# A change to a kernel

A Trainium2 kernel in Tile for eight cores. Each change is traced through the code before it is run; then its result is given, and at the end why.

## The inputs

From the reference program:

~~~python
kernel_name = 'mk_xattn_ffn_d1_seqx_r8_8928dd'
~~~

The reference program's inputs, by name, type and shape, before any split over the cores:

~~~text
x: bfloat16 [32, 128, 128]
ctx_2048: bfloat16 [32, 128, 256]
mask_BxS2_fk1: bfloat16 [32, 128]
L0_xattn_W_src: bfloat16 [256, 256]
L0_xattn_b_src: bfloat16 [256]
L0_xattn_W_tgt: bfloat16 [128, 128]
L0_xattn_b_tgt: bfloat16 [128]
L0_xattn_W_out: bfloat16 [128, 256]
L0_xattn_b_out: bfloat16 [128]
L0_ffn_gate_w: bfloat16 [8, 128]
L0_ffn_gate_b: bfloat16 [8]
L0_ffn_w0: bfloat16 [8, 256, 128]
L0_ffn_b0: bfloat16 [8, 256]
L0_ffn_w1: bfloat16 [8, 256, 128]
L0_ffn_b1: bfloat16 [8, 256]
L0_ffn_w2: bfloat16 [8, 128, 256]
L0_ffn_b2: bfloat16 [8, 128]
~~~

## The kernel

This version passes the check below.

~~~python
import contextlib
import concourse.bass as bass
import concourse.tile as tile
from concourse import mybir
from concourse.libnrt import (
    PhysicalAddress,
    get_dma_mask_from_physical,
    logical_to_physical_core_id,
)
from concourse.masks import make_identity
BF16 = mybir.dt.bfloat16
F16 = mybir.dt.float16
F32 = mybir.dt.float32
ACT = mybir.ActivationFunctionType
ALU = mybir.AluOpType
AX = mybir.AxisListType
CORES = ("core_a", "core_b", "hbm")
SHIFT = 3.5
LO, HI = 0.03125, 32768.0
NE = 8
WARM = 7
def input_shard_spec():
    return {
        "x": (CORES, None, None),
        "ctx_2048": (CORES, None, None),
        "mask_BxS2_fk1": (CORES, None),
        "L0_ffn_w0": (CORES, None, None),
        "L0_ffn_w1": (CORES, None, None),
        "L0_ffn_w2": (CORES, None, None),
        "L0_ffn_b0": (CORES, None),
        "L0_ffn_b1": (CORES, None),
    }
def kernel(tc, ins, outs):
    nc = tc.nc
    pe, dve, act, pool, sp = nc.tensor, nc.vector, nc.scalar, nc.gpsimd, nc.sync
    out = outs[0]
    x, ctxd, mask = ins["x"], ins["ctx_2048"], ins["mask_BxS2_fk1"]
    st = contextlib.ExitStack()
    with st:
        cst = st.enter_context(tc.sbuf_pool(name="cst", bufs=1))
        sb = st.enter_context(tc.sbuf_pool(name="sb", bufs=1))
        ps = st.enter_context(tc.psum_pool(name="ps", bufs=3))
        pss = st.enter_context(tc.psum_pool(name="pss", bufs=1))
        def psum(shape, dt=F32, name="pt"):
            return ps.tile(shape, dt, name=name, tag="pt")
        def bank(tag, shape, dt=F32):
            return pss.tile(shape, dt, name=tag, tag=tag)
        misc = bank("misc", [128, 512])
        wall = sb.tile([128, 8, 6, 128], F16, name="wall")
        bads = sb.tile([128, 8, 1], F32, name="bads")
        again = sb.tile([128, 8, 2, 256], BF16, name="again")
        every = sb.tile([128, 8, 2, 256], BF16, name="every")
        cc = st.enter_context(tc.collective(replica_groups=[list(range(8))], shared_outs=[wall[:], every[:], bads[:], again[:]], sems=6))
        blk = contextlib.ExitStack()
        blk.enter_context(tc.block(schedule_with_timeline_sim=True))
        marks = {}
        def mark(name, inst):
            marks[name] = inst
        def in_order(*names):
            for first, then in zip(names, names[1:]):
                tc.add_manual_dep(marks[then].ins, marks[first].ins.name, mybir.DependencyInfo(mybir.DependencyClass.NoSync, mybir.DependencyReason.DATA), reason="order")
        xs = sb.tile([128, 2, 2, 128], BF16, name="xs")
        ctx = sb.tile([128, 4, 256], BF16, name="ctx")
        wtgt = sb.tile([128, 128], BF16, name="wtgt")
        wsrc = sb.tile([128, 2, 256], BF16, name="wsrc")
        mskr = sb.tile([128, 512], BF16, name="mskr")
        mskb = mskr[:].rearrange("c (a o p j) -> c a o j p", a=2, o=1, j=2)
        bqp = sb.tile([128, 8, 32], BF16, name="bqp")
        w1n = sb.tile([128, 2, 128], BF16, name="w1n")
        w0n = sb.tile([128, 2, 128], BF16, name="w0n")
        w2n = sb.tile([128, 256], BF16, name="w2n")
        b1c = sb.tile([128, 2], BF16, name="b1c")
        b0c = sb.tile([128, 2], BF16, name="b0c")
        wout = sb.tile([128, 256], BF16, name="wout")
        bvc = sb.tile([128, 1], BF16, name="bvc")
        boutr = sb.tile([128, 128], BF16, name="boutr")
        gbb = sb.tile([128, 8], BF16, name="gbb")
        gws = sb.tile([8, 128], BF16, name="gws")
        b2s = sb.tile([8, 128], BF16, name="b2s")
        idf = cst.tile([128, 128], F32, name="idf")
        ones = cst.tile([128, 128], BF16, name="ones")
        ones2 = cst.tile([128, 512], BF16, name="ones2")
        shf = cst.tile([128, 1], F32, name="shf")
        eps = cst.tile([128, 1], F32, name="eps")
        mhalf = cst.tile([128, 4], F32, name="mhalf")
        sel = cst.tile([128, 2, 4, 32], BF16, name="sel")
        x2f = sb.tile([128, 2, 256], F16, name="x2f")
        scr = sb.tile([128, 2], F32, name="scr")
        sp.dma_start(out=xs[:].rearrange("p a j d -> p a (j d)"),
                     in_=x[:, :, :].rearrange("b t d -> (b t) d").rearrange("(a p j) d -> p a (j d)", a=2, j=2))
        sp.dma_start(out=wsrc[:], in_=ins["L0_xattn_W_src"][:, :].rearrange("(c o) i -> o c i", c=2))
        sp.dma_start(out=ctx[:], in_=ctxd[:, :, :].rearrange("b s i -> s b i"))
        make_identity(nc, idf[:])
        dve.memset(ones2[:], 1.0)
        dve.memset(ones[:], 1.0)
        dve.memset(shf[:], -SHIFT)
        dve.memset(eps[:], 1e-5)
        dve.memset(mhalf[:], -0.5)
        dve.memset(sel[:], 0.0)
        dve.memset(bqp[:], 0.0)
        dve.memset(boutr[:], 0.0)
        gwc = sb.tile([128, 128], F32, name="gwc")
        pool.memset(gwc[:], 0.0)
        for i in range(WARM):
            pe.matmul(misc[:], lhsT=ones2[:, 0:128], rhs=ones2[:], start=True, stop=True)
        sp.dma_start(out=wtgt[:], in_=ins["L0_xattn_W_tgt"][:, :])
        mflat = mask[:, :].rearrange("b t -> (b t)")
        sp.dma_start(out=mskr[:], in_=mflat.rearrange("(o n) -> o n", o=1).to_broadcast([128, 512]))
        with nc.allow_non_contiguous_dma(reason="small vectors"):
            sp.dma_start(out=bqp[0:1, :, 0:16], in_=ins["L0_xattn_b_tgt"][:].rearrange("(o h i) -> o h i", o=1, h=8))
            sp.dma_start(out=w1n[:], in_=ins["L0_ffn_w1"][0, :, :].rearrange("(p c) d -> p c d", c=2))
            sp.dma_start(out=w0n[:], in_=ins["L0_ffn_w0"][0, :, :].rearrange("(p c) d -> p c d", c=2))
            sp.dma_start(out=w2n[:], in_=ins["L0_ffn_w2"][0, :, :])
            pool.dma_start(out=b1c[:], in_=ins["L0_ffn_b1"][0, :].rearrange("(p c) -> p c", c=2))
            pool.dma_start(out=b0c[:], in_=ins["L0_ffn_b0"][0, :].rearrange("(p c) -> p c", c=2))
            sp.dma_start(out=wout[:], in_=ins["L0_xattn_W_out"][:, :])
            pool.dma_start(out=bvc[:], in_=ins["L0_xattn_b_src"][128:256].rearrange("(o c) -> o c", c=1))
            sp.dma_start(out=boutr[0:1, :], in_=ins["L0_xattn_b_out"][:].rearrange("(o c) -> o c", o=1))
            sp.dma_start(out=gws[:], in_=ins["L0_ffn_gate_w"][:, :])
            sp.dma_start(out=gbb[:], in_=ins["L0_ffn_gate_b"][:].rearrange("(o c) -> o c", o=1).to_broadcast([128, 8]))
            sp.dma_start(out=b2s[:], in_=ins["L0_ffn_b2"][:, :])
        act.activation(scr[:, 0:1], shf[:], ACT.Exp)
        dve.tensor_copy(sel[:, :, :, 0:16], idf[:].rearrange("p (g h i) -> p g h i", g=2, h=4))
        idb = cst.tile([128, 128], BF16, name="idb")
        dve.tensor_copy(idb[:], idf[:])
        idh = cst.tile([128, 128], F16, name="idh")
        dve.tensor_copy(idh[:], idf[:])
        idh2 = cst.tile([128, 128], F16, name="idh2")
        dve.tensor_scalar(out=idh2[:], in0=idf[:], scalar1=0.5, scalar2=None, op0=ALU.mult)
        def selw(g):
            return sel[:, g].rearrange("p h i -> p (h i)")
        mvs, rs = {}, {}
        def stats1(src, pref, j):
            if j == 0:
                mvs[pref] = sb.tile([128, 2, 2], F32, name=pref + "mv")
                rs[pref] = sb.tile([128, 2, 6], F32, name=pref + "bs")
            dve.bn_stats(rs[pref][:, j, :], src[:, j, :])
        def stats2(pref, root=False):
            bs, mv = rs[pref], mvs[pref]
            for j in range(2):
                dve.bn_aggr(mv[:, j, :], bs[:, j, :])
            ve = sb.tile([128, 2], F32, name=pref + "ve")
            if root:
                act.activation(ve[:], mv[:, :, 1], ACT.Sqrt, bias=eps[:, 0:1])
                r = rs[pref] = sb.tile([128, 2], F32, name=pref + "r")
                dve.reciprocal(r[:], ve[:])
                return
            dve.tensor_scalar(out=ve[:], in0=mv[:, :, 1], scalar1=1e-5, scalar2=None, op0=ALU.add)
            r = rs[pref] = sb.tile([128, 2], F32, name=pref + "r")
            pool.tensor_tensor(out=r[:], in0=ve[:], in1=mhalf[:, 0:2], op=ALU.pow)
        def stats(src, pref, root=False):
            for j in range(2):
                stats1(src, pref, j)
            stats2(pref, root)
        def normalize(eng, src, dst, pref):
            for j in range(2):
                eng.tensor_scalar(out=dst[:, j, :], in0=src[:, j, :], scalar1=mvs[pref][:, j, 0:1], scalar2=rs[pref][:, j:j + 1], op0=ALU.subtract, op1=ALU.mult)
        xn = sb.tile([128, 2, 2, 128], F32, name="xn")
        xh = sb.tile([128, 2, 2, 128], F16, name="xh")
        xl = sb.tile([128, 2, 2, 128], F16, name="xl")
        qT = sb.tile([128, 2, 2, 2, 128], F16, name="qT")
        kT = sb.tile([128, 2, 2, 2, 128], F16, name="kT")
        ctxT = sb.tile([128, 2, 2, 256], BF16, name="ctxT")
        wqT = sb.tile([128, 2, 128], BF16, name="wqT")
        wkT = sb.tile([128, 2, 2, 128], BF16, name="wkT")
        et = sb.tile([128, 2, 4, 2, 2, 128], F16, name="et")
        pxts, pscs = {}, {}
        def ctx_half(a):
            pct = psum([128, 2, 2, 128], BF16) if a else bank("psc1", [128, 2, 2, 128], BF16)
            for ic in range(2):
                for b in range(2):
                    pe.transpose(pct[:, ic, b, :], ctx[:, 2 * a + b, ic * 128:(ic + 1) * 128], idb[:])
            mark(f"ctx{a}", dve.tensor_tensor(out=ctxT[:, a], in0=pct[:].rearrange("p c b s -> p c (b s)"),
                                              in1=mskr[:, 256 * a:256 * a + 256].rearrange("p (c n) -> p c n", c=1).to_broadcast([128, 2, 256]), op=ALU.mult))
        def xt_half(a, eng):
            pxt = pxts[a] = (psum([128, 256])[:] if a else misc[:, 0:256]).rearrange("p (j n) -> p j n", j=2)
            for j in range(2):
                pe.transpose(pxt[:, j, :], xn[:, a, j, :], idf[:])
            mark(f"xh{a}", eng(xh[:, a], pxt))
        def xl_half(a):
            mark(f"xl{a}", dve.tensor_tensor(out=xl[:, a], in0=pxts[a], in1=xh[:, a], op=ALU.subtract))
        def q_half(a):
            pq = bank("psc0", [128, 2, 2, 128])
            for g in range(2):
                pe.matmul(pq[:, g], lhsT=wqT[:, g, :], rhs=xh[:, a], start=True, stop=False)
                pe.matmul(pq[:, g], lhsT=bqp[:, 4 * g:4 * g + 4, :].rearrange("o h i -> o (h i)"), rhs=ones2[:, 0:256], start=False, stop=True)
            mark(f"q{a}", dve.tensor_tensor(out=qT[:, a], in0=pq[:], in1=mskb[:, a].to_broadcast([128, 2, 2, 128]), op=ALU.mult))
        def k_half(a, eng):
            pk = psum([128, 2, 256]) if a else bank("psc3", [128, 2, 256])
            for g in range(2):
                for ic in range(2):
                    pe.matmul(pk[:, g, :], lhsT=wkT[:, ic, g, :], rhs=ctxT[:, a, ic, :], start=ic == 0, stop=ic == 1)
            mark(f"k{a}", eng(kT[:, a].rearrange("p g b s -> p g (b s)"), pk[:]))
        def score_half(a):
            psc = pscs[a] = [bank(f"psc{h}", [128, 2, 2, 128]) for h in range(4)]
            for b in range(2):
                for g in range(2):
                    for h in range(4):
                        pe.matmul(psc[h][:, b, g, :].rearrange("p (j t) -> p j t", j=2),
                                  lhsT=kT[32 * h:32 * h + 32, a, g, b, :],
                                  rhs=qT[32 * h:32 * h + 32, a, g, :, 64 * b:64 * b + 64],
                                  start=True, stop=True, skip_group_check=True)
        def exp_half(a):
            for h in range(4):
                act.activation(et[:, a, h].rearrange("p b g t -> p (b g t)"), pscs[a][h][:].rearrange("p b g t -> p (b g t)"), ACT.Exp, bias=shf[:, 0:1], scale=0.25)
        w1p = sb.tile([128, 2, 128], F16, name="w1p")
        w0p = sb.tile([128, 2, 128], F16, name="w0p")
        mine = sb.tile([128, 6, 128], F16, name="mine")
        def expert_fold(wp, wn, bc):
            for c in range(2):
                pool.tensor_tensor(out=wp[:, c, :], in0=wn[:, c, :], in1=wn[:, c, 127:128].to_broadcast([128, 128]), op=ALU.subtract)
            pool.tensor_copy(wp[:, :, 127], bc[:])
        def turn_w2():
            pw2 = psum([128, 2, 128], BF16)
            for c in range(2):
                pe.transpose(pw2[:, c, :], w2n[:].rearrange("p (h c) -> p c h", c=2)[:, c, :], idb[:])
            act.copy(mine[:, 4:6], pw2[:])
        def turn_w01():
            pw = psum([128, 4, 128], F16)
            for c in range(2):
                pe.transpose(pw[:, c, :], w1p[:, c, :], idh[:])
            for c in range(2):
                pe.transpose(pw[:, 2 + c, :], w0p[:, c, :], idh[:])
            mark("mine", dve.tensor_copy(mine[:, 0:4], pw[:]))
        wvT = sb.tile([128, 2, 128], BF16, name="wvT")
        ind = sb.tile([128, 4], F32, name="ind")
        va = sb.tile([128, 4, 8, 17], F16, name="va")
        bvb = sb.tile([128, 128], BF16, name="bvb")
        woT = sb.tile([128, 2, 128], BF16, name="woT")
        gwT = sb.tile([128, 8], F32, name="gwT")
        woF = sb.tile([128, 128], F32, name="woF")
        cv = sb.tile([128, 128], F32, name="cv")
        xb = sb.tile([128, 2, 2, 128], F32, name="xb")
        pind = misc[:, 256:260]
        def keep_mask():
            for b in range(4):
                pe.matmul(pind[:, b:b + 1], lhsT=mskr[:, b * 128:(b + 1) * 128], rhs=idb[:, 0:1], start=True, stop=True, skip_group_check=True)
            dve.tensor_scalar(out=ind[:], in0=pind, scalar1=0.0, scalar2=None, op0=ALU.not_equal)
            pool.tensor_copy(va[:, :, :, 16], ind[:].rearrange("p (b h) -> p b h", h=1).to_broadcast([128, 4, 8]))
        def value_weights():
            pwt = psum([128, 2, 128], BF16)
            for ic in range(2):
                pe.transpose(pwt[:, ic, :], wsrc[:, 1, ic * 128:(ic + 1) * 128], idb[:])
            act.copy(wvT[:], pwt[:])
        def values():
            pv = psum([128, 4, 128])
            for b in range(4):
                for ic in range(2):
                    pe.matmul(pv[:, b, :], lhsT=ctxT[:, b // 2, ic, 128 * (b % 2):128 * (b % 2) + 128], rhs=wvT[:, ic, :], start=ic == 0, stop=ic == 1)
            act.copy(va[:, :, :, 0:16], pv[:].rearrange("p b (h i) -> p b h i", h=8))
        def out_weights():
            pwt2 = psum([128, 2, 128], BF16)
            for ic in range(2):
                pe.transpose(pwt2[:, ic, :], wout[:, ic * 128:(ic + 1) * 128], idb[:])
            mark("woT", dve.tensor_copy(woT[:], pwt2[:]))
            pool.tensor_copy(woF[:], woT[:, 1, :])
        gsum = sb.tile([8, 1], F32, name="gsum")
        def gate_weights():
            mark("gsum", dve.reduce_sum(gsum[:], gws[:], axis=AX.X))
            dve.tensor_scalar(out=gsum[:], in0=gsum[:], scalar1=1.0 / 128, scalar2=None, op0=ALU.mult)
            dve.tensor_scalar(out=gwc[0:8, :], in0=gws[:], scalar1=gsum[:, 0:1], scalar2=None, op0=ALU.subtract)
            pgw = psum([128, 128])
            pe.transpose(pgw[:], gwc[:], idf[:])
            dve.tensor_copy(gwT[:], pgw[:, 0:8])
        def out_const():
            pcv = psum([128, 128])[:]
            pe.matmul(pcv, lhsT=bvb[:], rhs=woT[:, 1, :], start=True, stop=False, skip_group_check=True)
            pe.matmul(pcv, lhsT=ones[:], rhs=boutr[:], start=False, stop=True, skip_group_check=True)
            dve.tensor_copy(cv[:], pcv)
            for a in range(2):
                pool.tensor_tensor(out=xb[:, a], in0=xs[:, a], in1=cv[:].rearrange("p (j d) -> p j d", j=1).to_broadcast([128, 2, 128]), op=ALU.add)
        rd = sb.tile([128, 2, 2, 8], F32, name="rd")
        u = sb.tile([128, 2, 2, 128], F32, name="u")
        uT = sb.tile([128, 2, 2, 128], F32, name="uT")
        x1 = sb.tile([128, 2, 2, 128], F32, name="x1")
        n2 = sb.tile([128, 2, 2, 128], F16, name="n2")
        x2T = sb.tile([128, 2, 2, 128], F32, name="x2T")
        gT = sb.tile([8, 2, 2, 128], F16, name="gT")
        gb = sb.tile([128, 2, 8, 256], F16, name="gb")
        xg = sb.tile([128, 2, 8, 256], F16, name="xg")
        lgs, tops, s12s, ges, ths, ggs = {}, {}, {}, {}, {}, {}
        dm = sb.tile([128, 2, 2, 8], F32, name="dm")
        okc = sb.tile([128, 32], BF16, name="okc")
        cnt = sb.tile([128, 1], F32, name="cnt")
        bad = sb.tile([128, 1], F32, name="bad")
        anybad = sb.tile([128, 1], mybir.dt.int32, name="anybad")
        def safe_check():
            dve.tensor_scalar(out=okc[:], in0=dm[:].rearrange("p a b h -> p (a b h)"), scalar1=HI, scalar2=None, op0=ALU.is_le)
            pf = psum([128, 32])
            pe.matmul(pf[:], lhsT=ones[:], rhs=okc[:], start=True, stop=True)
            dve.reduce_sum(cnt[:], pf[:], axis=AX.X)
            dve.tensor_scalar(out=bad[:], in0=cnt[:], scalar1=4096.0, scalar2=None, op0=ALU.not_equal)
        neg = sb.tile([128, 512], F32, name="neg")
        sm = sb.tile([128, 4, 128], F32, name="sm")
        qs = sb.tile([128, 128], F16, name="qs")
        rmx = sb.tile([128, 4], F32, name="rmx")
        ets = sb.tile([128, 4, 128], F16, name="ets")
        def true_max_half(a):
            for b in range(2):
                for g in range(2):
                    ngb = neg[:, 128 * (2 * a + b):128 * (2 * a + b) + 128].rearrange("p (h s) -> p h s", h=1)
                    dve.tensor_copy(qs[:].rearrange("c (j t) -> c j t", j=2), qT[:, a, g, :, 64 * b:64 * b + 64])
                    for h in range(4):
                        pr = bank(f"psc{h}", [128, 128])
                        pe.matmul(pr[:].rearrange("p (h s) -> p h s", h=1), lhsT=qs[32 * h:32 * h + 32, :], rhs=kT[32 * h:32 * h + 32, a, g, b, :], start=True, stop=True)
                        dve.tensor_tensor(out=sm[:, h:h + 1, :], in0=pr[:].rearrange("p (h s) -> p h s", h=1), in1=ngb, op=ALU.add)
                    dve.reduce_max(rmx[:], sm[:], axis=AX.X)
                    dve.tensor_scalar(out=rmx[:], in0=rmx[:], scalar1=-0.25, scalar2=None, op0=ALU.mult)
                    for h in range(4):
                        act.activation(ets[:, h, :], sm[:, h, :], ACT.Exp, bias=rmx[:, h:h + 1], scale=0.25)
                    prt = psum([128, 4, 128], F16)
                    for h in range(4):
                        pe.transpose(prt[:, h, :], ets[:, h, :], idh[:])
                    dve.tensor_copy(et[:, a, :, b, g, :], prt[:])
        def av_half(a, flag=True):
            pu = misc[:, 0:272].rearrange("p (b h i) -> p b h i", b=2, h=8)
            for b in range(2):
                for g in range(2):
                    for h in range(4):
                        pe.matmul(pu[:, b, g * 4 + h, :], lhsT=et[:, a, h, b, g, :], rhs=va[:, 2 * a + b, g * 4 + h, :], start=True, stop=True, skip_group_check=True)
            mark(f"rd{a}", dve.reciprocal(rd[:, a], pu[:, :, :, 16]))
            mark(f"u{a}", dve.tensor_tensor(out=u[:, a].rearrange("p b (h i) -> p (b h) i", h=8),
                              in0=pu[:, :, :, 0:16].rearrange("p b h i -> p (b h) i"),
                              in1=rd[:, a].rearrange("p b (h i) -> p (b h) i", i=1).to_broadcast([128, 16, 16]), op=ALU.mult))
            if flag:
                dve.scalar_tensor_tensor(out=dm[:, a], in0=rd[:, a], scalar=LO * HI, in1=pu[:, :, :, 16], op0=ALU.mult, op1=ALU.max)
        pos = {}
        def proj_half(a, eng):
            po = pos[a] = bank("psc2", [128, 2, 128]) if a else psum([128, 2, 128])
            for j in range(2):
                pe.matmul(po[:, j, :], lhsT=xh[:, a, j, :], rhs=woT[:, 0, :], start=j == 0, stop=False, skip_group_check=True)
                pe.matmul(po[:, j, :], lhsT=xl[:, a, j, :], rhs=woT[:, 0, :], start=False, stop=False, skip_group_check=True)
            put = bank("psc3", [128, 2, 128]) if a else psum([128, 2, 128])
            for b in range(2):
                pe.transpose(put[:, b, :], u[:, a, b, :], idf[:])
            eng(uT[:, a].rearrange("c j (b p) -> c b j p", b=2), put[:].rearrange("c b (j p) -> c b j p", j=2))
        def proj2_half(a):
            po = pos[a]
            for j in range(2):
                pe.matmul(po[:, j, :], lhsT=uT[:, a, j, :], rhs=woF[:], start=False, stop=True, skip_group_check=True)
            dve.tensor_tensor(out=x1[:, a], in0=po[:], in1=xb[:, a], op=ALU.add)
        def raw_half(a):
            pct = psum([128, 2, 128])
            for j in range(2):
                pe.transpose(pct[:, j, :], x1[:, a, j, :], idf[:])
            act.copy(x2T[:, a], pct[:])
        def trans_half(a):
            pnt = psum([128, 2, 128], F16)
            for j in range(2):
                pe.transpose(pnt[:, j, :], n2[:, a, j, :], idh[:])
            dve.tensor_copy(x2f[0:127, a].rearrange("c (j p) -> c j p", j=2), pnt[0:127])
        def gate_logits(a):
            pl = psum([128, 2, 8])
            for j in range(2):
                pe.matmul(pl[:, j, :], lhsT=x2T[:, a, j, :], rhs=gwT[:], start=True, stop=True)
            lg = lgs[a] = sb.tile([128, 2, 8], F32, name=f"lg{a}")
            for j in range(2):
                dve.scalar_tensor_tensor(out=lg[:, j, :], in0=pl[:, j, :], scalar=rs[f"l2{a}"][:, j:j + 1], in1=gbb[:], op0=ALU.mult, op1=ALU.add)
        def gate_top(a):
            lg = lgs[a]
            top = tops[a] = sb.tile([128, 2, 8], F32, name=f"top{a}")
            for j in range(2):
                dve.max(top[:, j, :], lg[:, j, :])
        def gate_sum(a):
            lg, top = lgs[a], tops[a]
            s12 = s12s[a] = sb.tile([128, 2, 1], F32, name=f"s12{a}")
            dve.tensor_tensor(out=s12[:], in0=top[:, :, 0:1], in1=top[:, :, 1:2], op=ALU.add)
            ge = ges[a] = sb.tile([128, 2, 8], F32, name=f"ge{a}")
            dve.tensor_tensor(out=ge[:], in0=lg[:], in1=top[:, :, 1:2].to_broadcast([128, 2, 8]), op=ALU.is_ge)
        def gate_tanh(a):
            lg = lgs[a]
            ce = sb.tile([128, 2, 8], F32, name=f"ce{a}")
            dve.scalar_tensor_tensor(out=ce[:], in0=s12s[a][:].to_broadcast([128, 2, 8]), scalar=-0.5, in1=lg[:], op0=ALU.mult, op1=ALU.add)
            th = ths[a] = sb.tile([128, 2, 8], F32, name=f"th{a}")
            act.activation(th[:], ce[:], ACT.Tanh)
        def gate2_half(a):
            gg = ggs[a] = sb.tile([128, 2, 8], F16, name=f"gg{a}")
            dve.scalar_tensor_tensor(out=gg[:], in0=ths[a][:], scalar=1.0, in1=ges[a][:], op0=ALU.add, op1=ALU.mult)
        def spread(a, ep, eng):
            gg = ggs[a]
            pg = bank(f"psc{2 + ep % 2}", [128, 2, 2, 128]) if a == 0 else psum([128, 2, 2, 128])
            for i in range(2):
                for j in range(2):
                    pe.matmul(pg[:, i, j, :], lhsT=gg[:, j, 2 * ep + i:2 * ep + i + 1].to_broadcast([128, 128]), rhs=idh2[:], start=True, stop=True)
            act.copy(gb[:, a, 2 * ep:2 * ep + 2].rearrange("p e (j n) -> p e j n", j=2), pg[:])
            eng.tensor_tensor(
                out=xg[:, a, 2 * ep:2 * ep + 2], in0=gb[:, a, 2 * ep:2 * ep + 2],
                in1=x2f[:, a].rearrange("c (e n) -> c e n", e=1).to_broadcast([128, 2, 256]), op=ALU.mult)
        def gtrans(a):
            pgt = psum([8, 2, 128], F16)
            for j in range(2):
                pe.transpose(pgt[:, j, :], ggs[a][:, j, :], idh[:])
            dve.tensor_scalar(out=gT[:, a], in0=pgt[:], scalar1=0.5, scalar2=None, op0=ALU.mult)
        y = sb.tile([128, 2, 2, 128], BF16, name="y")
        sl = sb.tile([128, 2, 8, 512], F16, name="sl")
        ag = sb.tile([128, 2, 8, 2, 256], F16, name="ag")
        paccs = {}
        def up(a, e):
            p1 = bank(f"psc{e % 2}", [128, 512])
            for c in range(2):
                pe.matmul(p1[:, c * 256:(c + 1) * 256], lhsT=wall[:, e, c, :], rhs=x2f[:, a], start=True, stop=True)
            act.activation(sl[:, a, e, :], p1[:], ACT.Silu)
        p0s = sb.tile([128, 8, 512], F16, name="p0s")
        def gated(a, e, tag=None, split=False):
            p0 = bank(tag or f"psc{2 + e % 2}", [128, 512])
            for c in range(2):
                pe.matmul(p0[:, c * 256:(c + 1) * 256], lhsT=wall[:, e, 2 + c, :], rhs=xg[:, a, e, :], start=True, stop=True)
            if split:
                act.copy(p0s[:, e, :], p0[:])
            dve.tensor_tensor(out=ag[:, a, e].rearrange("p c n -> p (c n)"), in0=p0s[:, e, :] if split else p0[:], in1=sl[:, a, e, :], op=ALU.mult)
        def down(a, e):
            if e == 0:
                paccs[a] = misc[:, 0:256].rearrange("p (j n) -> p j n", j=2)
            for c in range(2):
                for j in range(2):
                    pe.matmul(paccs[a][:, j, :], lhsT=ag[:, a, e, c, j * 128:(j + 1) * 128], rhs=wall[:, e, 4 + c, :], start=e == 0 and c == 0 and j == 0, stop=False, skip_group_check=True)
        def finish_half(a):
            for j in range(2):
                pe.matmul(paccs[a][:, j, :], lhsT=gT[:, a, j, :], rhs=b2s[:], start=False, stop=True, skip_group_check=True)
            dve.tensor_tensor(out=y[:, a], in0=paccs[a], in1=x1[:, a], op=ALU.add)
        stats(xs[:, 0], "l10")
        normalize(dve, xs[:, 0], xn[:, 0], "l10")
        pwk = bank("psc0", [128, 2, 2, 128])
        for ic in range(2):
            for g in range(2):
                pe.matmul(pwk[:, ic, g, :], lhsT=wsrc[:, 0, ic * 128:(ic + 1) * 128], rhs=selw(g), start=True, stop=True)
        act.copy(wkT[:], pwk[:])
        ctx_half(0)
        xt_half(0, act.copy)
        pwq = bank("psc2", [128, 2, 128])
        for g in range(2):
            pe.matmul(pwq[:, g, :], lhsT=wtgt[:], rhs=selw(g), start=True, stop=True)
        act.copy(wqT[:], pwq[:])
        k_half(0, act.copy)
        q_half(0)
        stats(xs[:, 1], "l11")
        expert_fold(w1p, w1n, b1c)
        expert_fold(w0p, w0n, b0c)
        value_weights()
        score_half(0)
        exp_half(0)
        normalize(dve, xs[:, 1], xn[:, 1], "l11")
        ctx_half(1)
        turn_w2()
        keep_mask()
        values()
        k_half(1, dve.tensor_copy)
        xt_half(1, dve.tensor_copy)
        turn_w01()
        pool.memset(x2f[:], 1.0)
        pool.tensor_copy(bvb[:], bvc[:, 0:1].to_broadcast([128, 128]))
        blk.close()
        inc = cc.remote_dma_broadcast_einops(wall[:].rearrange("p r c d -> p r (c d)"), mine[:].rearrange("p c d -> p (c d)"), remote_sem=cc.sems[0], repeat="R p f -> S p R f")
        cc.wait_inc(cc.sems[0], inc, acquire=[wall[:]])
        blk.enter_context(tc.block(schedule_with_timeline_sim=True))
        q_half(1)
        score_half(1)
        exp_half(1)
        xl_half(0)
        av_half(0)
        out_weights()
        out_const()
        xl_half(1)
        gate_weights()
        in_order("q0", "xh1", "k1", "mine")
        in_order("xl0", "q1", "woT", "u0", "xl1")
        in_order("u0", "gsum")
        act.activation(scr[:, 1:2], et[:, 1, 3, 1, 1, 127:128], ACT.Silu)
        proj_half(0, dve.tensor_copy)
        proj2_half(0)
        av_half(1)
        proj_half(1, act.copy)
        raw_half(0)
        stats(x1[:, 0], "l20")
        normalize(dve, x1[:, 0], n2[:, 0], "l20")
        trans_half(0)
        gate_logits(0)
        gate_top(0)
        gate_sum(0)
        gate_tanh(0)
        gate2_half(0)
        proj2_half(1)
        raw_half(1)
        stats(x1[:, 1], "l21")
        normalize(dve, x1[:, 1], n2[:, 1], "l21")
        up(0, 0)
        up(0, 1)
        spread(0, 0, dve)
        spread(0, 1, dve)
        trans_half(1)
        gate_logits(1)
        gate_top(1)
        gate_sum(1)
        gate_tanh(1)
        gate2_half(1)
        up(0, 2)
        up(0, 3)
        gated(0, 0)
        gated(0, 1)
        up(0, 4)
        spread(0, 2, pool)
        down(0, 0)
        up(0, 5)
        spread(0, 3, pool)
        up(0, 6)
        up(0, 7)
        gtrans(0)
        safe_check()
        for e in range(2, 8):
            gated(0, e)
            down(0, e - 1)
            up(1, e - 2)
            if e < 6:
                spread(1, e - 2, pool)
        gtrans(1)
        up(1, 6)
        gated(1, 0)
        down(0, 7)
        finish_half(0)
        up(1, 7)
        gated(1, 1, "psc3")
        for e in range(2, 8):
            gated(1, e, f"psc{(2, 3, 0, 1)[e % 4]}", split=e in (3, 5, 7))
            down(1, e - 2)
        down(1, 6)
        down(1, 7)
        finish_half(1)
        blk.close()
        inc = cc.remote_dma_broadcast_einops(bads[:], bad[:], remote_sem=cc.sems[3], repeat="R p f -> S p R f")
        cc.wait_inc(cc.sems[3], inc, acquire=[bads[:]])
        orow = out[:, :, :].rearrange("b t d -> (b t) d").rearrange("(r a p j) d -> p r a (j d)", r=8, a=2, j=2)
        def gather(slot, dst, eng, engines):
            for arm in tc.SwitchCoreId(engines, n=256):
                rank = arm.logical % 8
                p0id = logical_to_physical_core_id(arm.logical - rank, arm.node_id_4, trn_type="TRN2")
                pa = PhysicalAddress.from_phys(p0id, node_id=arm.node_id_4)
                m = get_dma_mask_from_physical(int(arm) % 128, p0id)
                if rank:
                    for a in range(2):
                        cc.remote_dma(dst[:, rank, a, :], y[:, a].rearrange("p j d -> p (j d)"), remote_sem=cc.sems[slot + a], pid=pa.pnc, routing_id=pa.rid, dma_engine_mask=m)
                else:
                    tot = 0
                    for r in range(1, 8):
                        pr = logical_to_physical_core_id(arm.logical + r, arm.node_id_4, trn_type="TRN2")
                        tot += bin(get_dma_mask_from_physical(pr, p0id)).count("1")
                    cc.wait_entry_barrier(synchronizes=[dst[:]])
                    for a in range(2):
                        cc.wait_inc(cc.sems[slot + a], tot, acquire=[dst[:, :, a, :]])
                    for a in range(2):
                        eng.dma_start(out=orow[:, 0, a, :], in_=y[:, a].rearrange("p j d -> p (j d)"))
                        eng.dma_start(out=orow[:, 1:8, a, :], in_=dst[:, 1:8, a, :])
        gather(1, every, sp, [mybir.EngineType.Pool, mybir.EngineType.SP])
        dve.reduce_max(anybad[:], bads[:].rearrange("p r o -> p (r o)"), axis=AX.X)
        flag = nc.values_load(anybad[0:1, 0:1], engines=(mybir.EngineType.Pool, mybir.EngineType.Activation, mybir.EngineType.PE, mybir.EngineType.DVE))
        with tc.If(flag != 0, preferred_fallthrough_block=False):
            dve.tensor_scalar(out=neg[:], in0=mskr[:], scalar1=0.0, scalar2=-1e30, op0=ALU.is_equal, op1=ALU.mult)
            for a in range(2):
                true_max_half(a)
                av_half(a, False)
                proj_half(a, dve.tensor_copy)
                proj2_half(a)
                raw_half(a)
                stats(x1[:, a], f"l2{a}")
                normalize(dve, x1[:, a], n2[:, a], f"l2{a}")
                trans_half(a)
                gate_logits(a)
                gate_top(a)
                gate_sum(a)
                gate_tanh(a)
                gate2_half(a)
                gtrans(a)
                for e in range(8):
                    if e % 2 == 0:
                        spread(a, e // 2, dve)
                    up(a, e)
                    gated(a, e)
                    down(a, e)
                finish_half(a)
            gather(4, again, pool, [mybir.EngineType.Pool])
~~~

## The check

Each version is built for the chip and then run in the instruction-level simulator with its race detector on. The run must end, and the outputs must be finite and agree with the reference within bounds. A version can fail by a data race, a semaphore race, a deadlock, NaN or inf, wrong values, a read of memory that it has not written, or a refusal by the build. The simulator fills memory that was never written with NaN and refuses most reads of bytes that still belong to an earlier tile. Tile gives a tile its slot at its first write; tiles of one tag take their slots in the order in which the code first writes them, while other ready work may be reordered; a deadlock over slots is found when the kernel is built.

## Change 1, to the kernel above

~~~diff
--- before.py
+++ after.py
@@ -252,7 +252,7 @@
             pwt2 = psum([128, 2, 128], BF16)
             for ic in range(2):
                 pe.transpose(pwt2[:, ic, :], wout[:, ic * 128:(ic + 1) * 128], idb[:])
-            mark("woT", dve.tensor_copy(woT[:], pwt2[:]))
+            act.copy(woT[:], pwt2[:])
             pool.tensor_copy(woF[:], woT[:, 1, :])
         gsum = sb.tile([8, 1], F32, name="gsum")
         def gate_weights():
@@ -441,12 +441,14 @@
         exp_half(0)
         normalize(dve, xs[:, 1], xn[:, 1], "l11")
         ctx_half(1)
+        xt_half(1, dve.tensor_copy)
         turn_w2()
         keep_mask()
+        out_weights()
         values()
         k_half(1, dve.tensor_copy)
-        xt_half(1, dve.tensor_copy)
         turn_w01()
+        out_const()
         pool.memset(x2f[:], 1.0)
         pool.tensor_copy(bvb[:], bvc[:, 0:1].to_broadcast([128, 128]))
         blk.close()
@@ -458,13 +460,7 @@
         exp_half(1)
         xl_half(0)
         av_half(0)
-        out_weights()
-        out_const()
         xl_half(1)
-        gate_weights()
-        in_order("q0", "xh1", "k1", "mine")
-        in_order("xl0", "q1", "woT", "u0", "xl1")
-        in_order("u0", "gsum")
         act.activation(scr[:, 1:2], et[:, 1, 3, 1, 1, 127:128], ACT.Silu)
         proj_half(0, dve.tensor_copy)
         proj2_half(0)
@@ -472,6 +468,7 @@
         proj_half(1, act.copy)
         raw_half(0)
         stats(x1[:, 0], "l20")
+        gate_weights()
         normalize(dve, x1[:, 0], n2[:, 0], "l20")
         trans_half(0)
         gate_logits(0)
@@ -525,6 +522,10 @@
         down(1, 6)
         down(1, 7)
         finish_half(1)
+        in_order("q0", "xh1", "k1", "mine")
+        in_order("xl0", "k1")
+        in_order("q1", "u0")
+        in_order("u0", "gsum")
         blk.close()
         inc = cc.remote_dma_broadcast_einops(bads[:], bad[:], remote_sem=cc.sems[3], repeat="R p f -> S p R f")
         cc.wait_inc(cc.sems[3], inc, acquire=[bads[:]])
~~~

### Trace

1. The hunks, in order.
- `out_weights`: the `woT` evacuation moves from DVE to `act.copy`, and mark "woT" is gone. Touches `pwt2` (tag pt), `woT`, `woF`.
- First block: `xt_half(1, ...)` moves ahead of `turn_w2()`. `out_weights()` goes between `keep_mask()` and `values()`, and `out_const()` after `turn_w01()`. Touches tag pt (3 slots), `xh`, `bvb`, `cv`, `xb`.
- Second block: `out_weights`, `out_const`, `gate_weights` and the three `in_order` lines leave.
- `gate_weights()` returns after `stats(x1[:, 0], "l20")`.
- Four `in_order` calls stand after `finish_half(1)`: q0, xh1, k1, mine; xl0, k1; q1, u0; u0, gsum.

2. Is `act.copy(woT[:], pwt2[:])` legal? It is a ScalarE read of a bf16 PSUM tile into bf16 SBUF, [128,2,128] on both sides. ScalarE may read PSUM in any dtype at element alignment, as the Trainium skill's PSUM page states. `pool.tensor_copy(woF[:], woT[:, 1, :])` reads SBUF only, after that write. No surviving `in_order` names "woT", so no lookup in `marks` misses.

3. Do the tag pt slots run out in the first block? In code order: ctx_half(1) takes slot 0 and frees it at mark ctx1. `xt_half(1)` takes slot 1, which stays live into the second block, where `xl_half(1)` reads it. `turn_w2` (slot 2), `out_weights`, `values`, `k_half(1)`, `turn_w01` and `out_const` then rotate through the other two slots, each evacuated inside its own function. One long-lived holder in three slots leaves two that turn over, so the slots alone give no cycle. Banks: misc, psc0 to psc3 and three pt make eight, unchanged.

4. Do the early readers have their data? `out_weights` reads `wout`, loaded by `sp.dma_start(out=wout[:], ...)`, and `idb`, both earlier. `xt_half(1)` reads `xn[:, 1]`, written by `normalize(dve, xs[:, 1], xn[:, 1], "l11")` two calls above it. Both close there.

5. Who writes what `out_const` reads? Its first matmul is `pe.matmul(pcv, lhsT=bvb[:], rhs=woT[:, 1, :], start=True, stop=False, ...)`. `woT` is written in step 4's call. `boutr` has a memset and a DMA, `ones` a memset. For `bvb` the only writer is `pool.tensor_copy(bvb[:], bvc[:, 0:1].to_broadcast([128, 128]))`. The new order is:
`turn_w01()`, `out_const()`, `pool.memset(x2f[:], 1.0)`, `pool.tensor_copy(bvb[:], ...)`.
The writer therefore comes two statements after the reader. Before the change, `out_const()` stood in the second block, after that copy.

6. Could automatic dependencies put the copy first? They follow code order: a read traced before the write becomes a write-after-read edge, so the copy waits for the matmul. No other statement writes `bvb`; `bvc` is a different tile and its DMA fills only that tile. The matmul thus reads 128 x 128 bf16 values that nothing has written, in a tile that has had no first write and so no slot. If simulated, the bytes are NaN, and were the read not refused, `dve.tensor_copy(cv[:], pcv)` would carry them through `xb` and `x1` to every row of `y`. The unwritten read comes before any of that.

7. Do the order edges hold? `in_order("q0", "xh1", "k1", "mine")` matches the code order of the first block. `in_order("q1", "u0")` and `("u0", "gsum")` match the second, where `gate_weights()` follows `av_half(0)`. `in_order("xl0", "k1")` differs: `k_half(1, dve.tensor_copy)` is in the block that ends at the first `blk.close()`, while `xl_half(0)` is in the block opened after the `wall` broadcast wait. The edge makes an earlier-block DVE instruction follow a later-block one. Whether an edge across closed blocks is dropped or forms a cycle is not decided by the printed lines, and the Trainium skill does not say. A deadlock at build is a possible rival.

8. Does the moved `gate_weights()` still precede its reader? `gwT` is first read in `gate_logits(0)`, called after it and after `trans_half(0)`. `pgw` takes a pt slot and is evacuated at once. That place is sound.

9. Weighing: the `bvb` read before its only write holds on every schedule, and it is met already where the matmul is traced or first run. The backwards edge xl0 to k1 is a second fault of uncertain effect. The forecast is a failure by a read of memory never written, with a deadlock from the edge ranked behind it.

Verdict before the run: it reads memory that it has not written, or goes out of bounds (chance of passing: 3 in 100).

### Result

The version deadlocked.

~~~text
concourse.bass_interp.DeadlockException: Deadlock detected!
Core 0, ins I-114, BassTileConditionalBlock from kernel.py::454 deadlocked waiting for instruction I-409, InstTensorTensor from kernel.py::181 to start in instruction I-114
Core 0, ins I-376, InstRemoteDMABroadcastHostgenTriggerAnt from kernel.py::455 deadlocked waiting for instruction I-367, InstTensorCopy from kernel.py::224 to complete in instruction I-376
Core 0, ins I-376, InstRemoteDMABroadcastHostgenTriggerAnt from kernel.py::455 deadlocked waiting for instruction I-334, InstTensorCopy from kernel.py::217 to complete in instruction I-376
Core 0, ins I-377, InstRemoteWaitInc from kernel.py::456 deadlocked waiting for instruction I-376, InstRemoteDMABroadcastHostgenTriggerAnt from kernel.py::455 to complete in instruction I-377
Core 0, ins I-378, BassTileConditionalBlock from kernel.py::529 deadlocked waiting for instruction I-167, InstDMACopy from kernel.py::110 to complete in instruction I-378
Core 0, ins I-378, BassTileConditionalBlock from kernel.py::529 deadlocked waiting for instruction I-318, InstActivation from kernel.py::205 to complete in instruction I-378
Core 0, ins I-378, BassTileConditionalBlock from kernel.py::529 deadlocked waiting for instruction I-337, InstMatmult from kernel.py::237 to complete in instruction I-378
Core 0, ins I-378, BassTileConditionalBlock from kernel.py::529 deadlocked waiting for instruction I-164, InstMatmult from kernel.py::105 to complete in instruction I-378
Core 0, ins I-378, BassTileConditionalBlock from kernel.py::529 deadlocked waiting for instruction I-315, InstActivation from kernel.py::205 to complete in instruction I-
~~~

## Trying a fix

Step 7 found it: block I-114, closed at line 454, waits for I-409, the line 181 subtraction of `xl_half(0)` in the later block, which `in_order("xl0", "k1")` demands. `xl_half(0)` belongs before `k_half(1)`. Step 6's `bvb` copy must also precede `out_const()`. The message is cut.

~~~diff
--- before.py
+++ after.py
@@ -447,9 +447,10 @@
         out_weights()
         values()
+        xl_half(0)
         k_half(1, dve.tensor_copy)
         turn_w01()
+        pool.tensor_copy(bvb[:], bvc[:, 0:1].to_broadcast([128, 128]))
         out_const()
         pool.memset(x2f[:], 1.0)
-        pool.tensor_copy(bvb[:], bvc[:, 0:1].to_broadcast([128, 128]))
         blk.close()
         inc = cc.remote_dma_broadcast_einops(wall[:].rearrange("p r c d -> p r (c d)"), mine[:].rearrange("p c d -> p (c d)"), remote_sem=cc.sems[0], repeat="R p f -> S p R f")
@@ -459,5 +460,4 @@
         score_half(1)
         exp_half(1)
-        xl_half(0)
         av_half(0)
         xl_half(1)
~~~

Both ends of the edge xl0 to k1 now lie in the first block, in code order, and `bvb` is written before its matmul. `xl_half(0)` needs only `pxts[0]` and `xh[:, 0]`, both made earlier, and `misc` is next overwritten at columns 0 to 255 by `av_half(0)`. The remaining risk is the pt slot that `xt_half(1)` holds into the second block, leaving two of three slots to turn over; that should suffice. Chance of passing: 85 in 100.

The patched version passed the check.

The run confirms that the deadlock is gone and, though not on a chip, that the patched version passes. The patch cures the fault. It gives up the place of `xl_half(0)` in the second block: the subtraction now precedes `k1` and `mine`, and so the `wall` broadcast. Dropping `in_order("xl0", "k1")` is another place to mend. No run tested the `bvb` move alone; its need rests on the code, where `out_const()` would read `bvb` before its only writer.

## Why change 1 failed

The rule comes from the code and the message: an edge that makes an earlier block wait for a later one cannot be met when the later block needs what the earlier one makes. Before the change nothing crossed: `in_order("xl0", "q1", "woT", "u0", "xl1")` lay wholly in the second block, and `in_order("q0", "xh1", "k1", "mine")` wholly in the first.

On a chip. The build stops while the instructions are being ordered, so no program exists and nothing reaches a chip.

The trace in hindsight. Step 7 reached the true cause and then gave it up: it said that an edge across closed blocks "is not decided by the printed lines". The lines did decide. `xl_half(0)` takes `xh[:, a]` and `pxts[a]`, which `xt_half(0, act.copy)` fills in the first block, so the second block needs the first while the edge makes the first need the second. Assumed without checking was that such an edge might be dropped.

Step 9 also ranked wrongly. It called the `bvb` read "met already where the matmul is traced"; the build traced past `out_const()` without stopping there, and the ordering failed before any simulated read. Steps 5 and 6 read the `bvb` order correctly: `out_const()` stood before its only writer. What that would have done was not run. The patched version does not have it, since the copy now precedes `out_const()`.

Step 3 also miscounted its start: `value_weights()` takes the first pt tile, ahead of `ctx_half(1)`. It evacuates that tile itself, so the step's conclusion is not changed.

To carry over. When a change moves calls between scheduled blocks or adds manual order edges, place both named instructions in their blocks and reject any edge that makes an earlier block wait for a later one that needs what the earlier one makes. A fault in ordering the instructions stops the build ahead of any fault that needs the program to run.
